# A change to a kernel

A Trainium2 kernel in raw Bass. Each change is traced through the code before it is run; then its result is given, and at the end why.

## The inputs

From the reference program:

~~~python
kernel_name = 'mk_macaron_d1_jaxref_r8_4761d8'
_drawn_inputs = setup_inputs
def setup_inputs(seed: int=0):
    np.random.seed(seed)
    _w = jnp.asarray
    def _L0_attn_setup():
        import jax, jax.numpy as jnp
        import numpy as np
        B, S, D = (2, 256, 256)
        H = 16
        HD = D // H
        key = jax.random.key(seed)
        ks = jax.random.split(key, 6)
        s = 1.0 / np.sqrt(D)
        return {'inputs': jax.random.normal(ks[0], (B, S, D), dtype=jnp.float32), 'w_q': jax.random.normal(ks[1], (D, D), dtype=jnp.float32) * s, 'w_k': jax.random.normal(ks[2], (D, D), dtype=jnp.float32) * s, 'w_v': jax.random.normal(ks[3], (D, D), dtype=jnp.float32) * s, 'w_o': jax.random.normal(ks[4], (D, D), dtype=jnp.float32) * s, 'b_o': jax.random.normal(ks[5], (D,), dtype=jnp.float32) * 0.02}
    _L0_attn_in = _L0_attn_setup()
    def _L0_ffn_setup():
        import jax, jax.numpy as jnp
        import numpy as np
        NUM_EXPERTS = 8
        TOP_K = 2
        key = jax.random.key(seed)
        ks = jax.random.split(key, 5)
        B, L, D, H = (2, 256, 256, 512)
        return {'layer_input': jax.random.normal(ks[0], (B, L, D), jnp.float32), 'router_weight': jax.random.normal(ks[1], (NUM_EXPERTS, D), jnp.float32) * 0.02, 'w_in': jax.random.normal(ks[2], (NUM_EXPERTS, 2 * H, D), jnp.float32) * 0.02, 'w_out': jax.random.normal(ks[3], (NUM_EXPERTS, D, H), jnp.float32) * 0.02, 'bias': jax.random.normal(ks[4], (D,), jnp.float32) * 0.02}
    _L0_ffn_in = _L0_ffn_setup()
    _d = {'L0_attn_inputs': _L0_attn_in['inputs'], 'L0_attn_w_q': _L0_attn_in['w_q'], 'L0_attn_w_k': _L0_attn_in['w_k'], 'L0_attn_w_v': _L0_attn_in['w_v'], 'L0_attn_w_o': _L0_attn_in['w_o'], 'L0_attn_b_o': _L0_attn_in['b_o'], 'L0_ffn_router_weight': _L0_ffn_in['router_weight'], 'L0_ffn_w_in': _L0_ffn_in['w_in'], 'L0_ffn_w_out': _L0_ffn_in['w_out'], 'L0_ffn_bias': _L0_ffn_in['bias']}
    _x0 = _d['L0_attn_inputs']
    _d['L0_attn_inputs'] = jax.random.normal(jax.random.fold_in(jax.random.key(seed), 1), (4, 256, 256), dtype=_x0.dtype)
    del _x0
    return _d
def setup_inputs(seed=0):
    import zlib
    import numpy as np
    out = dict(_drawn_inputs(seed))
    spreads = {}
    factors = {'L0_attn_b_o': 2.732,
     'L0_ffn_router_weight': 3.912,
     'L0_ffn_w_in': 3.387,
     'L0_ffn_w_out': 3.394}
    for name, (base, spread) in spreads.items():
        noise = np.random.default_rng([zlib.crc32(name.encode()), seed]).standard_normal(out[name].shape)
        drawn = base * np.exp(spread * noise) if base else spread * noise
        out[name] = jnp.asarray(drawn.astype(out[name].dtype))
    for name, factor in factors.items():
        out[name] = (out[name] * factor).astype(out[name].dtype)
    return out
~~~

## The kernel

This version passes the check below. Parts that the changes do not touch are left out, as marked.

~~~python
# ... lines 1 to 4 stand in the diff
ACT = mybir.ActivationFunctionType
F32 = mybir.dt.float32
# ... lines 7 to 12 stand in the diff
T = BATCH * SEQ
TILES = T // P
DK = D // P
E, TOPK, H = 8, 2, 512
HK = H // P
HEADS, HD = 16, 16
HPC = P // HD
VW = HD + 1
BLOCKS = (TOPK * T + E * (P - 1)) // P
EVEN, ODD = (BLOCKS + 1) // 2, BLOCKS // 2
PAIRS = TOPK * TILES
NEG = -1.0e30
AHEAD = 4
# ... lines 26 to 31 stand in the diff
        def sb(name, shape, dt=F32):
            return ctx.enter_context(nc.sbuf_tensor(name, shape, dt))
        def sem(name):
            return ctx.enter_context(nc.semaphore(name))
# ... lines 36 to 44 stand in the diff
        ident = sb("ident", [P, P])
        ident_b = sb("ident_b", [P, P], BF16)
        neg_mask = sb("neg_mask", [P, P], BF16)
        before = sb("before", [P, P], F16)
        ones = sb("ones", [P, P], F16)
        col = sb("col", [P, P])
        rev = sb("rev", [P, E])
        block_edge = sb("block_edge", [P, E])
        expert_before = sb("expert_before", [P, E, E])
        block_no = sb("block_no", [P, BLOCKS])
        pair_id = sb("pair_id", [P, PAIRS])
        trash_id = sb("trash_id", [P, BLOCKS])
# ... lines 57 to 64 stand in the diff
        rstd = sb("rstd", [P, TILES])
        logits = sb("logits", [P, TILES, E])
        logits2 = sb("logits2", [P, TILES, E])
        top = sb("top", [P, TOPK, TILES])
        hit = sb("hit", [P, TILES, E])
        first = sb("first", [P, TILES])
# ... lines 71 to 75 left out
        gate = sb("gate", [P, TOPK, TILES])
        over_edge = sb("over_edge", [P, E, E])
        n_blocks = sb("n_blocks", [P, E])
        first_block = sb("first_block", [P, E])
        end_block = sb("end_block", [P, E])
        place = sb("place", [P, TILES, E])
        placed = sb("placed", [P, TOPK, TILES, E])
        slot = sb("slot", [P, PAIRS])
# ... lines 84 to 92 stand in the diff
        scatter_row = sb("scatter_row", [P, BLOCKS], I32)
        gather_row = sb("gather_row", [P, BLOCKS], I32)
# ... lines 95 to 128 stand in the diff
        xnT_in_psum = sem("xnT_in_psum")
        xnT_ready = sem("xnT_ready")
        bias_added = sem("bias_added")
        x_added = sem("x_added")
# ... lines 133 to 137 left out
        ranks_done = sem("ranks_done")
        hot_ready = sem("hot_ready")
        pairs_done = sem("pairs_done")
# ... lines 141 to 147 stand in the diff
        g_done = sem("g_done")
        gT_in_psum = sem("gT_in_psum")
        gT_ready = sem("gT_ready")
# ... lines 151 to 156 stand in the diff
        k_done = sem("k_done")
        q_ready = sem("q_ready")
        k_ready = sem("k_ready")
# ... lines 160 to 171 left out
        o_done = sem("o_done")
        attn_added = sem("attn_added")
        block = ctx.enter_context(nc.Block())
        def after_first(f, j, n):
            return f or not isinstance(j, int) or j >= n
        def bc(ap, axis, shape):
            return ap.unsqueeze(axis).to_broadcast(shape)
        x_rows = x_in.rearrange("b (j p) d -> p (b j) d", p=P)
        out_rows = out.rearrange("b (j p) d -> p (b j) d", p=P)
        xn_rows = xn_dram.rearrange("(i p) d -> p i d", p=P)
# ... lines 182 to 210 stand in the diff
            def then(ins):
                steps[0] += 1
                ins.then_inc(const_step, 1)
                pool.wait_ge(const_step, steps[0])
            def iota(t, pattern, base, mult):
# ... lines 216 to 231 left out
            iota(pair_id[:, :].rearrange("p (k i) -> p k i", k=TOPK), [[T, TOPK], [P, TILES]], 1, 1)
            iota(trash_id[:, :], [[P, BLOCKS]], TOPK * T + 1, 1)
            then(pool.memset(neg_mask[:, :], 0.0))
            select(neg_mask[:, :], [[-1, P]], 0, 1, ALU.is_ge, NEG)
            then(pool.tensor_copy(ident_b[:, :], ident[:, :]))
# ... lines 237 to 248 stand in the diff
                    .then_inc(bias_added, 1)
            def gather(f, j):
                if f or j >= 2:
                    pool.wait_ge(xT_in_psum, f * BLOCKS + max(j - 1, 0))
                pool.indirect_dma_start(out=xb[j % 2][:, :], out_offset=None, in_=xn_dram,
                                        in_offset=bass.IndirectOffsetOnAxis(ap=gather_row[:, j:j + 1], axis=0))\
                    .then_inc(gathered[j % 2], 16)
            def scatter(f, j):
                pool.wait_ge(y_copied, f * BLOCKS + j + 1)
                pool.indirect_dma_start(out=y_dram, in_=y[j % 2][:, :], in_offset=None,
                                        out_offset=bass.IndirectOffsetOnAxis(ap=scatter_row[:, j:j + 1], axis=0))\
# ... lines 260 to 279 stand in the diff
                    if h >= 4:
                        pool.wait_ge(scores_done, b * HEADS + (h - 3))
                    pool.tensor_tensor(k_head[h % 4][:, :], kT[:, h // HPC, :],
                                       head_mask[:, h % HPC:h % HPC + 1].to_broadcast([P, SEQ]), ALU.mult).then_inc(k_head_ready, 1)
            ffn(1)
        @block.scalar
        def _(act):
            def turn_out(phase):
                for pair in range(TILES // 2):
                    act.wait_ge(xnT_in_psum, 4 * phase + pair + 1)
# ... lines 290 to 313 stand in the diff
                copy_xT(f, 0, 0)
                silu(f, 0, 0)
                copy_xT(f, 1, 1)
# ... lines 317 to 322 stand in the diff
                for j in range(PEELED):
                    body(j, j % 2, j // 2)
                with act.Fori(0, LOOPED) as i:
                    for u in range(2):
                        body(i * 2 + (PEELED + u), (PEELED + u) % 2, i + (PEELED + u) // 2)
                for j in range(AFTER, BLOCKS):
# ... lines 329 to 335 stand in the diff
                    .then_inc(v_ready, 1)
            with act.Fori(0, BATCH) as b:
                act.wait_ge(q_done, b + 1)
                act.activation(qT[:, :, :], bank[7][:, :].rearrange("p (k t) -> p k t", k=DK), ACT.Copy,
                               scale=1.0 / SEQ ** 0.5).then_inc(q_ready, 1)
                for t in range(HEADS + 2):
                    if t < HEADS:
                        act.wait_ge(max_done, b * HEADS + (t + 1))
                        if t >= 3:
                            act.wait_ge(probsT_done, b * HEADS + (t - 2))
# ... lines 346 to 349 left out
                    if t >= 2 and t % 2:
                        h = t - 2
                        act.wait_ge(probsT_done, b * HEADS + (h + 1))
                        if h >= 2:
                            act.wait_ge(pv_done, b * HEADS + (h - 1))
                        act.activation(probsT[1][:, :, :], bank[4][:, 0:3 * P].rearrange("p (k t) -> p k t", k=3),
                                       ACT.Copy).then_inc(probsT_odd, 1)
# ... lines 357 to 361 left out
        def _(dve):
            steps = [0]
            def then(ins):
# ... lines 365 to 390 stand in the diff
                    then(dve.tensor_reduce(top[:, k, :], values[:, :, :], AX_X, ALU.max))
                    then(dve.tensor_tensor(hit[:, :, :], values[:, :, :], bc(top[:, k, :], 2, te), ALU.is_equal))
                    then(dve.tensor_tensor(hit[:, :, :], hit[:, :, :], bc(rev[:, :], 1, te), ALU.mult))
                    then(dve.tensor_reduce(first[:, :], hit[:, :, :], AX_X, ALU.max))
                    then(dve.tensor_tensor(choice[:, k, :, :], bc(rev[:, :], 1, te), bc(first[:, :], 2, te), ALU.is_equal))
                    if k == 0:
                        then(dve.scalar_tensor_tensor(logits2[:, :, :], choice[:, 0, :, :], -3.0e38, logits[:, :, :],
# ... lines 398 to 403 stand in the diff
                then(dve.tensor_reduce(n_blocks[:, :], over_edge[:, :, :], AX_X, ALU.add))
                then(dve.tensor_tensor(over_edge[:, :, :], expert_before[:, :, :], bc(n_blocks[:, :], 1, [P, E, E]), ALU.mult))
                then(dve.tensor_reduce(first_block[:, :], over_edge[:, :, :], AX_X, ALU.add))
                then(dve.tensor_tensor(end_block[:, :], first_block[:, :], n_blocks[:, :], ALU.add))
# ... lines 408 to 416 left out
                then(dve.tensor_tensor(blk_hot[:, :, :], bc(blk_i[:, :], 2, [P, PAIRS, BLOCKS]),
                                       bc(block_no[:, :], 1, [P, PAIRS, BLOCKS]), ALU.is_equal))
                then(dve.tensor_tensor(blk_pair[:, :, :], blk_hot[:, :, :], bc(pair_id[:, :], 2, [P, PAIRS, BLOCKS]), ALU.mult))
                dve.tensor_tensor(row_hot[:, :, :], bc(row_i[:, :], 2, [P, PAIRS, P]), bc(col[:, :], 1, [P, PAIRS, P]),
                                  ALU.is_equal).then_inc(hot_ready, 1)
                then(dve.tensor_tensor(past[:, :, :], bc(end_block[:, :], 1, [P, BLOCKS, E]),
# ... lines 423 to 428 stand in the diff
                then(dve.scalar_tensor_tensor(scatter_row[:, :], pair_of[:, :], 1.0, empty[:, :], ALU.subtract, ALU.add))
                then(dve.tensor_scalar(wrap[:, :], pair_of[:, :], T + 0.5, -float(T), ALU.is_gt, ALU.mult))
                then(dve.scalar_tensor_tensor(wrap[:, :], pair_of[:, :], 1.0, wrap[:, :], ALU.subtract, ALU.add))
                dve.tensor_scalar(gather_row[:, :], wrap[:, :], 0.0, None, ALU.max).then_inc(plan_ready, 1)
                dve.wait_ge(e1_ready, f + 1)
                then(dve.tensor_scalar(den[:, :], e1[:, :], 1.0, None, ALU.add))
# ... lines 435 to 477 stand in the diff
                dve.tensor_copy(kT[:, :, :], bank[3][:, :].rearrange("p (k t) -> p k t", k=DK)).then_inc(k_ready, 1)
                for t in range(HEADS + 2):
                    if t < HEADS:
                        dve.wait_ge(scores_done, b * HEADS + (t + 1))
                        if t >= 4:
                            dve.wait_ge(probs_ready, b * HEADS + (t - 3))
# ... lines 484 to 486 left out
                    if t >= 2 and t % 2 == 0:
                        h = t - 2
                        dve.wait_ge(probsT_done, b * HEADS + (h + 1))
                        if h >= 2:
                            dve.wait_ge(pv_done, b * HEADS + (h - 1))
                        dve.tensor_copy(probsT[0][:, :, :], bank[3][:, 0:3 * P].rearrange("p (k t) -> p k t", k=3))\
                            .then_inc(probsT_even, 1)
                dve.wait_ge(pv_done, b * HEADS + HEADS)
                for qt in range(2):
                    cv = bank[5 + qt][:, 0:HEADS * VW].rearrange("p (h w) -> p h w", w=VW)
                    ins = dve.reciprocal(inv_sum[:, qt, :], cv[:, :, HD])
                ins.then_inc(inv_ready, 1)
                dve.wait_ge(inv_ready, b + 1)
                for qt in range(2):
                    cv = bank[5 + qt][:, 0:HEADS * VW].rearrange("p (h w) -> p h w", w=VW)
                    ins = dve.tensor_tensor(ctxv[:, qt, :, :], cv[:, :, 0:HD], bc(inv_sum[:, qt, :], 2, [P, HEADS, HD]),
                                            ALU.mult)
                ins.then_inc(ctx_ready, 1)
                dve.wait_ge(o_done, b + 1)
                rows = x[:, bass.ds(b * 2, 2), :]
# ... lines 507 to 513 stand in the diff
                for pair in range(TILES // 2):
                    pe.wait_ge(xn_ready, TILES * phase + 2 * pair + 2)
                    if pair >= 2:
                        pe.wait_ge(xnT_ready, 4 * phase + pair - 1)
                    for k in range(DK):
                        for i in range(2):
                            at = k * 256 + i * P
                            last = pe.transpose(bank[pair % 2][:, at:at + P], xn[:, 2 * pair + i, k * P:(k + 1) * P],
                                                ident[:, :])
                    last.then_inc(xnT_in_psum, 1)
            def route(f):
                for i in range(TILES):
                    if i % 2 == 0:
                        pe.wait_ge(xnT_ready, 8 * f + i // 2 + 1)
                    for k in range(DK):
                        last = pe.matmul(bank[7][:, i * E:(i + 1) * E], xnT[:, k, i * P:(i + 1) * P], wr[:, k, :],
                                         start=(k == 0), stop=(k == DK - 1))
                last.then_inc(logits_done, 1)
# ... lines 532 to 538 left out
                for i in range(TILES):
                    last = pe.matmul(bank[6][:, 0:E], ones[:, :], chosen[:, i, :], start=(i == 0), stop=(i == TILES - 1))
                last.then_inc(ranks_done, 1)
                pe.wait_ge(hot_ready, f + 1)
                for q in range(PAIRS):
                    last = pe.matmul(bank[7][:, 0:BLOCKS], row_hot[:, q, :], blk_pair[:, q, :], start=(q == 0),
                                     stop=(q == PAIRS - 1))
                last.then_inc(pairs_done, 1)
# ... lines 547 to 553 stand in the diff
            def expert(j):
                return pe.value_load(block_expert[0:1, bass.ds(j, 1)], min_val=0, max_val=E - 1)
# ... lines 556 to 578 stand in the diff
                pe.wait_ge(gT_ready, f * BLOCKS + j + 1)
                if after_first(f, j, 1):
                    pe.wait_ge(y_copied, f * BLOCKS + j)
                for c in range(HK):
                    last = pe.matmul(bank[6][:, 0:D], gT[:, c, :], w_out[:, bass.ds(e, 1), c, :], start=(c == 0),
                                     stop=(c == HK - 1))
                last.then_inc(y_done, 1)
            def ffn(f):
                turn(2 * f)
                if f == 0:
# ... lines 589 to 600 stand in the diff
                    turn_gated(f, j, u)
                    if project_next:
                        project(f, j + 1, 1 - u, 1)
                    if turn_next:
                        turn_block(f, j + 2, u, of_parity + (base[u] + 2))
                    combine(f, j)
                for j in range(PEELED):
                    body(j, j % 2, j // 2)
                with pe.Fori(0, LOOPED) as i:
                    for u in range(2):
# ... lines 611 to 618 stand in the diff
            pe.wait_ge(xnT_ready, 8)
            for t in range(TILES):
                if t >= 3:
                    pe.wait_ge(v_ready, t - 2)
                for k in range(DK):
                    last = pe.matmul(bank[t % 3][:, 0:D], xnT[:, k, t * P:(t + 1) * P], wv[:, k, :], start=(k == 0),
# ... lines 625 to 630 stand in the diff
                        for k in range(DK):
                            last = pe.matmul(to[:, c * SEQ:(c + 1) * SEQ], w[:, k, c * P:(c + 1) * P],
                                             xnT[:, k, bass.ds(b * SEQ, SEQ)], start=(k == 0), stop=(k == DK - 1))
                    last.then_inc(signal, 1)
                pe.wait_ge(q_ready, b + 1)
                for t in range(HEADS + 3):
                    if t < HEADS:
                        c = t // HPC
                        s = bank[t % 3]
                        pe.wait_ge(k_head_ready, b * HEADS + (t + 1))
                        if t >= 3:
                            pe.wait_ge(probs_ready, b * HEADS + (t - 2))
# ... lines 643 to 647 left out
                    if 2 <= t < HEADS + 2:
                        h = t - 2
                        pe.wait_ge(probs_ready, b * HEADS + (h + 1))
                        if h < 2:
                            pe.wait_ge(k_ready, b + 1)
                        if h >= 2:
                            pe.wait_ge(probsT_odd if h % 2 else probsT_even, b * (HEADS // 2) + h // 2)
                        for i in range(3):
                            last = pe.transpose(bank[3 + h % 2][:, i * P:(i + 1) * P], probs[h % 3][:, i, :], ident[:, :])
                        last.then_inc(probsT_done, 1)
                    if t >= 3:
                        h = t - 3
                        pr = probsT[h % 2]
                        if h % 2:
                            pe.wait_ge(probsT_odd, b * (HEADS // 2) + h // 2 + 1)
                        else:
                            pe.wait_ge(probsT_even, b * (HEADS // 2) + h // 2 + 1)
                        at = slice(h * VW, (h + 1) * VW)
# ... lines 666 to 668 left out
                        pe.matmul(bank[6][:, at], pr[:, 2, :], v1, start=False, stop=True).then_inc(pv_done, 1)
                pe.wait_ge(ctx_ready, b + 1)
                for c in range(DK):
                    for qt in range(2):
                        heads = ctxv[:, qt, c * HPC:(c + 1) * HPC, :].rearrange("p h d -> p (h d)")
                        last = pe.transpose(bank[7][:, c * SEQ + qt * P:c * SEQ + (qt + 1) * P], heads, ident[:, :])
                last.then_inc(ctxT_done, 1)
                pe.wait_ge(ctxT_ready, b + 1)
                for qt in range(2):
                    for c in range(DK):
                        last = pe.matmul(bank[5][:, qt * D:(qt + 1) * D], ctxT[:, c, qt * P:(qt + 1) * P], wo[:, c, :],
                                         start=(c == 0), stop=(c == DK - 1))
# ... lines 681 to 687 stand in the diff
        a = np.asarray(inputs[name])
        return np.ascontiguousarray(np.swapaxes(a, -1, -2) if turned else a)
# ... lines 690 to 702 left out
    ins = [nc.dram_tensor(f"in_{n}", a.shape, F32, kind="ExternalInput").ap() for n, a in arrays.items()]
# ... lines 704 to 706 left out
~~~

## The check

Each version is built for the chip and then run in the instruction-level simulator with its race detector on. The run must end, and the outputs must be finite and agree with the reference within bounds. A version can fail by a data race, a semaphore race, a deadlock, NaN or inf, wrong values, a read of memory that it has not written, or a refusal by the build. The simulator fills memory that was never written with NaN and refuses most reads of bytes that still belong to an earlier tile.

## Change 1, to the kernel above

~~~diff
--- before.py
+++ after.py
@@ -1,4 +1,5 @@
 from contextlib import ExitStack
+import numpy as np
 import concourse.bass as bass
 from concourse import mybir
 ALU = mybir.AluOpType
@@ -7,6 +8,7 @@
 F16 = mybir.dt.float16
 BF16 = mybir.dt.bfloat16
 I32 = mybir.dt.int32
+F32R = mybir.dt.float32r
 AX_X = mybir.AxisListType.X
 P = 128
 BATCH, SEQ, D = 4, 256, 256
@@ -26,6 +28,9 @@
 PEELED = 3
 LOOPED = (BLOCKS - 2 - PEELED) // 2
 AFTER = PEELED + 2 * LOOPED
+STAGES = 3
+CONSTS = 20
+TPAIRS = TILES // 2
 EPS = 1e-5
 def build(nc, x_in, wq_in, wk_in, wv_in, wo_in, bo_in, wr_in, win_in, wout_in, bias_in, out):
     with ExitStack() as ctx:
@@ -36,9 +41,56 @@
         bank = [ctx.enter_context(nc.psum_tensor(f"bank{i}", [P, 512], F32)) for i in range(8)]
         xn_dram = nc.dram_tensor("xn_scratch", (T, D), F32, kind="Internal").ap()
         y_dram = nc.dram_tensor("y_scratch", (TOPK * T + BLOCKS * P, D), F32, kind="Internal").ap()
-        w_in = sb("w_in", [P, E, DK, 2 * H])
+        w_hi = sb("w_hi", [P, E, DK, 2 * H], F32R)
+        w_lo = sb("w_lo", [P, E, DK, 2 * H], F32R)
         w_out = sb("w_out", [P, E, HK, D])
-        wq, wk, wv, wo = (sb(n, [P, DK, D]) for n in ("wq", "wk", "wv", "wo"))
+        xT_hi = [sb(f"xT_hi{u}", [P, DK, P], F32R) for u in range(2)]
+        xT_lo = [sb(f"xT_lo{u}", [P, DK, P], F32R) for u in range(2)]
+        arena = sb("arena", [P, 2560 + TOPK * TILES * D])
+        def view(base, at, shape, dt=F32, names="abc"):
+            words = int(np.prod(shape)) * (1 if dt in (F32, I32) else 2) // (1 if dt in (F32, I32) else 4)
+            v = base[:, at:at + words]
+            if dt != F32:
+                v = v.bitcast(dt)
+            if len(shape) > 1:
+                dims = names[:len(shape)]
+                v = v.rearrange(f"p ({' '.join(dims)}) -> p {' '.join(dims)}", **dict(zip(dims[1:], shape[1:])))
+            return v, at + words
+        w_out_words = w_out[:, :, :, :].rearrange("p e c d -> p (e c d)")
+        free_experts = E - 2 * STAGES
+        stage = [view(w_out_words, (free_experts + 2 * i) * HK * D, [DK, 2 * H])[0] for i in range(STAGES)]
+        xn, at = view(arena, 0, [TILES, D])
+        xnT, at = view(arena, at, [DK, T])
+        row_hot, at_hot = view(arena, at, [PAIRS, P], F16)
+        blk_hot, at_hot = view(arena, at_hot, [PAIRS, BLOCKS])
+        blk_pair, at_hot = view(arena, at_hot, [PAIRS, BLOCKS], F16)
+        qT, at = view(arena, at, [DK, SEQ])
+        kT, at = view(arena, at, [DK, SEQ])
+        k_head = [None] * 4
+        for i in range(4):
+            k_head[i], at = view(arena, at, [SEQ])
+        attn_w = [None] * 4
+        at = 0
+        for i in range(4):
+            attn_w[i], at = view(w_out_words, at, [DK, D])
+        wq, wk, wv, wo = attn_w
+        v, at = view(w_out_words, at, [TILES, HEADS, VW])
+        probs, probsT = [None] * 3, [None] * 2
+        for i in range(3):
+            probs[i], at = view(w_out_words, at, [3, P])
+        for i in range(2):
+            probsT[i], at = view(w_out_words, at, [3, P])
+        ctxv, at = view(w_out_words, at, [2, HEADS, HD])
+        ctxT, at = view(w_out_words, at, [DK, SEQ])
+        xb, y = [None] * 2, [None] * 2
+        at = 0
+        for i in range(2):
+            xb[i], at = view(arena, at, [D])
+            y[i], at = view(arena, at, [D])
+        sa, at = view(arena, at, [H])
+        g, at = view(arena, at, [H])
+        gT, at = view(arena, at, [HK, P])
+        y_in, at = view(arena, at, [TOPK, TILES, D])
         wr = sb("wr", [P, DK, E])
         bias_half = sb("bias_half", [P, D])
         bo = sb("bo", [P, D])
@@ -57,8 +109,6 @@
         head_mask = sb("head_mask", [P, HPC])
         minus_half = sb("minus_half", [P, TILES])
         x = sb("x", [P, TILES, D])
-        xn = sb("xn", [P, TILES, D])
-        xnT = sb("xnT", [P, DK, T])
         stats = sb("stats", [P, TILES, 6])
         mv = sb("mv", [P, TILES, 2])
         var_eps = sb("var_eps", [P, TILES])
@@ -84,9 +134,6 @@
         slot_i = sb("slot_i", [P, PAIRS], I32)
         row_i = sb("row_i", [P, PAIRS], I32)
         blk_i = sb("blk_i", [P, PAIRS], I32)
-        row_hot = sb("row_hot", [P, PAIRS, P], F16)
-        blk_hot = sb("blk_hot", [P, PAIRS, BLOCKS])
-        blk_pair = sb("blk_pair", [P, PAIRS, BLOCKS], F16)
         pair_of = sb("pair_of", [P, BLOCKS])
         empty = sb("empty", [P, BLOCKS])
         wrap = sb("wrap", [P, BLOCKS])
@@ -95,34 +142,20 @@
         past = sb("past", [P, BLOCKS, E])
         block_expert_f = sb("block_expert_f", [P, BLOCKS])
         block_expert = sb("block_expert", [P, BLOCKS], I32)
-        xb = [sb(f"xb{u}", [P, D]) for u in range(2)]
-        xT = [sb(f"xT{u}", [P, DK, P]) for u in range(2)]
-        sa = [sb(f"sa{u}", [P, H]) for u in range(2)]
-        g = [sb(f"g{u}", [P, H]) for u in range(2)]
-        gT = sb("gT", [P, HK, P])
-        y = [sb(f"y{u}", [P, D]) for u in range(2)]
-        y_in = sb("y_in", [P, TOPK, TILES, D])
-        qT = sb("qT", [P, DK, SEQ])
-        kT = sb("kT", [P, DK, SEQ])
-        k_head = [sb(f"k_head{u}", [P, SEQ]) for u in range(4)]
-        v = sb("v", [P, TILES, HEADS, VW])
         neg_max = [sb(f"neg_max{u}", [P, 2]) for u in range(4)]
-        probs = [sb(f"probs{u}", [P, 3, P]) for u in range(3)]
-        probsT = [sb(f"probsT{u}", [P, 3, P]) for u in range(2)]
         inv_sum = sb("inv_sum", [P, 2, HEADS])
-        ctxv = sb("ctxv", [P, 2, HEADS, HD])
-        ctxT = sb("ctxT", [P, DK, SEQ])
-        x_loaded = [sem(f"x_loaded{i}") for i in range(2)]
+        x_loaded = [sem(f"x_loaded{i}") for i in range(TPAIRS)]
         small_loaded = sem("small_loaded")
         attn_w_loaded = sem("attn_w_loaded")
-        win_loaded = sem("win_loaded")
+        stage_loaded = [sem(f"stage_loaded{i}") for i in range(STAGES)]
+        w_hi_ready = sem("w_hi_ready")
+        w_lo_front = sem("w_lo_front")
+        w_lo_back = sem("w_lo_back")
+        wout_loaded = sem("wout_loaded")
         xn_stored = sem("xn_stored")
-        y_loaded = sem("y_loaded")
+        y_loaded = [sem(f"y_loaded{i}") for i in range(TPAIRS)]
         out_stored = sem("out_stored")
         const_step = sem("const_step")
-        const_ready = sem("const_ready")
-        stats_done = sem("stats_done")
-        mv_done = sem("mv_done")
         var_ready = sem("var_ready")
         rstd_ready = sem("rstd_ready")
         xn_ready = sem("xn_ready")
@@ -141,7 +174,8 @@
         plan_ready = sem("plan_ready")
         gathered = [sem(f"gathered{u}") for u in range(2)]
         xT_in_psum = sem("xT_in_psum")
-        xT_ready = sem("xT_ready")
+        xT_hi_ready = sem("xT_hi_ready")
+        xT_lo_ready = sem("xT_lo_ready")
         a_done = sem("a_done")
         b_done = sem("b_done")
         silu_done = sem("silu_done")
@@ -151,6 +185,7 @@
         y_done = sem("y_done")
         y_copied = sem("y_copied")
         scattered = [sem(f"scattered{u}") for u in range(2)]
+        ones_ready = sem("ones_ready")
         v_done = sem("v_done")
         v_ready = sem("v_ready")
         q_done = sem("q_done")
@@ -182,29 +217,48 @@
         y_rows = y_dram[0:TOPK * T, :].rearrange("(k i p) d -> p k i d", p=P, k=TOPK)
         @block.sync
         def _(sp):
-            for half in range(2):
-                rows = slice(half * TILES // 2, (half + 1) * TILES // 2)
-                sp.dma_start(x[:, rows, :], x_rows[:, rows, :]).then_inc(x_loaded[half], 16)
+            for i in range(TPAIRS):
+                rows = slice(2 * i, 2 * i + 2)
+                sp.dma_start(x[:, rows, :], x_rows[:, rows, :]).then_inc(x_loaded[i], 16)
             sp.dma_start(wr[:, :, :], wr_in.rearrange("(k p) e -> p k e", p=P)).then_inc(small_loaded, 16)
             sp.dma_start(bias_half[:, :], bias_in.partition_broadcast(P)).then_inc(small_loaded, 16)
             sp.dma_start(bo[:, :], bo_in.partition_broadcast(P)).then_inc(small_loaded, 16)
+            def load_w_out(first, last):
+                sp.dma_start(w_out[:, first:last, :, :],
+                             wout_in[first:last].rearrange("e (k p) n -> p (e k) n", p=P)).then_inc(wout_loaded, 16)
+            def split(e):
+                sp.wait_ge(w_hi_ready, e + 1)
+                sp.wait_ge(w_lo_front, e + 1)
+                sp.wait_ge(w_lo_back, e + 1)
             for e in range(E):
-                sp.dma_start(w_in[:, e, :, :], win_in[e].rearrange("(k p) n -> p k n", p=P)).then_inc(win_loaded, 16)
-                sp.dma_start(w_out[:, e, :, :], wout_in[e].rearrange("(k p) n -> p k n", p=P)).then_inc(win_loaded, 16)
-            for dst, src in ((wq, wq_in), (wk, wk_in), (wv, wv_in), (wo, wo_in)):
-                sp.dma_start(dst[:, :, :], src.rearrange("(k p) n -> p k n", p=P)).then_inc(attn_w_loaded, 16)
+                if e >= STAGES:
+                    split(e - STAGES)
+                sp.dma_start(stage[e % STAGES][:, :, :], win_in[e].rearrange("(k p) n -> p k n", p=P))\
+                    .then_inc(stage_loaded[e % STAGES], 16)
+            load_w_out(0, free_experts)
+            for e in range(E - STAGES, E):
+                split(e)
+                at = free_experts + 2 * (e % STAGES)
+                load_w_out(at, at + 2)
             for f in range(2):
-                sp.wait_ge(xn_ready, TILES * (2 * f + 1))
-                sp.dma_start(xn_rows, xn[:, :, :]).then_inc(xn_stored, 16)
+                if f == 0:
+                    sp.wait_ge(y_done, BLOCKS)
+                    for dst, src in ((wq, wq_in), (wk, wk_in), (wv, wv_in), (wo, wo_in)):
+                        sp.dma_start(dst[:, :, :], src.rearrange("(k p) n -> p k n", p=P)).then_inc(attn_w_loaded, 16)
+                else:
+                    sp.wait_ge(o_done, BATCH)
+                    for e in range(0, E, 2):
+                        load_w_out(e, e + 2)
                 sp.wait_ge(scattered[0], 16 * EVEN * (f + 1))
                 sp.wait_ge(scattered[1], 16 * ODD * (f + 1))
-                for i in range(0, TILES, 2):
+                for i in range(TPAIRS):
                     for k in range(TOPK):
-                        sp.dma_start(y_in[:, k, i:i + 2, :], y_rows[:, k, i:i + 2, :]).then_inc(y_loaded, 16)
+                        sp.dma_start(y_in[:, k, 2 * i:2 * i + 2, :], y_rows[:, k, 2 * i:2 * i + 2, :])\
+                            .then_inc(y_loaded[i], 16)
             for i in range(0, TILES, 2):
                 sp.wait_ge(x_added, TILES + i + 2)
                 sp.dma_start(out_rows[:, i:i + 2, :], x[:, i:i + 2, :]).then_inc(out_stored, 16)
-            sp.wait_ge(out_stored, 16 * TILES // 2)
+            sp.wait_ge(out_stored, 16 * TPAIRS)
         @block.gpsimd
         def _(pool):
             steps = [0]
@@ -237,12 +291,18 @@
             then(pool.memset(head_mask[:, :], 1.0))
             select(head_mask[:, :], [[-HD, HPC]], 0, 1, ALU.is_ge, 0.0)
             select(head_mask[:, :], [[HD, HPC]], HD - 1, -1, ALU.is_ge, 0.0)
-            pool.memset(v[:, :, :, HD:VW], 1.0).then_inc(const_ready, 1)
+            assert steps[0] == CONSTS
             pool.wait_ge(small_loaded, 48)
             then(pool.tensor_scalar(bias_half[:, :], bias_half[:, :], 0.5, None, ALU.mult))
             def inverse_root(phase):
-                pool.wait_ge(var_ready, phase + 1)
-                pool.tensor_tensor(rstd[:, :], var_eps[:, :], minus_half[:, :], ALU.pow).then_inc(rstd_ready, 1)
+                for i in range(TPAIRS):
+                    pool.wait_ge(var_ready, TPAIRS * phase + i + 1)
+                    two = slice(2 * i, 2 * i + 2)
+                    pool.tensor_tensor(rstd[:, two], var_eps[:, two], minus_half[:, two], ALU.pow).then_inc(rstd_ready, 1)
+            def split_back(e):
+                pool.wait_ge(w_hi_ready, e + 1)
+                pool.tensor_tensor(w_lo[:, e, 1, :], stage[e % STAGES][:, 1, :], w_hi[:, e, 1, :].bitcast(F32),
+                                   ALU.subtract).then_inc(w_lo_back, 1)
             def add_bias(phase, b):
                 pool.wait_ge(xn_ready, TILES * (phase + 1))
                 pool.tensor_tensor(x[:, :, :], x[:, :, :], bc(b[:, :], 1, [P, TILES, D]), ALU.add)\
@@ -260,20 +320,27 @@
                     .then_inc(scattered[j % 2], 16)
             def ffn(f):
                 inverse_root(2 * f)
-                add_bias(2 * f, bias_half)
+                if f == 0:
+                    for e in range(E):
+                        split_back(e)
                 pool.wait_ge(plan_ready, f + 1)
                 pool.wait_ge(xn_stored, 16 * (f + 1))
                 if f:
-                    pool.wait_ge(y_loaded, 16 * TILES * f)
+                    for i in range(TPAIRS):
+                        pool.wait_ge(y_loaded[i], 16 * TOPK)
                 for j in range(AHEAD):
                     gather(f, j)
                 for j in range(BLOCKS):
                     if j + AHEAD < BLOCKS:
                         gather(f, j + AHEAD)
                     scatter(f, j)
+                    if j == 2:
+                        add_bias(2 * f, bias_half)
             ffn(0)
             inverse_root(1)
             add_bias(1, bo)
+            pool.wait_ge(attn_w_loaded, 64)
+            pool.memset(v[:, :, :, HD:VW], 1.0).then_inc(ones_ready, 1)
             with pool.Fori(0, BATCH) as b:
                 pool.wait_ge(k_ready, b + 1)
                 for h in range(HEADS):
@@ -290,24 +357,40 @@
                     act.activation(xnT[:, :, pair * 256:(pair + 1) * 256],
                                    bank[pair % 2][:, :].rearrange("p (k t) -> p k t", k=DK), ACT.Copy)\
                         .then_inc(xnT_ready, 1)
+            def split_front(e):
+                act.wait_ge(stage_loaded[e % STAGES], 16 * (e // STAGES + 1))
+                act.activation(w_hi[:, e, :, :], stage[e % STAGES][:, :, :], ACT.Copy).then_inc(w_hi_ready, 1)
             def copy_xT(f, j, u):
                 act.wait_ge(xT_in_psum, f * BLOCKS + j + 1)
                 if after_first(f, j, 2):
                     act.wait_ge(b_done, f * BLOCKS + j - 1)
-                act.activation(xT[u][:, :, :], bank[5][:, 0:D].rearrange("p (k t) -> p k t", k=DK), ACT.Copy)\
-                    .then_inc(xT_ready, 1)
+                act.activation(xT_hi[u][:, :, :], bank[5][:, 0:D].rearrange("p (k t) -> p k t", k=DK), ACT.Copy)\
+                    .then_inc(xT_hi_ready, 1)
             def silu(f, j, u):
                 act.wait_ge(a_done, f * BLOCKS + j + 1)
-                if after_first(f, j, 2):
-                    act.wait_ge(g_done, f * BLOCKS + j - 1)
-                act.activation(sa[u][:, :], bank[u][:, :], ACT.Silu).then_inc(silu_done, 1)
+                if after_first(f, j, 1):
+                    act.wait_ge(g_done, f * BLOCKS + j)
+                act.activation(sa[:, :], bank[u][:, :], ACT.Silu).then_inc(silu_done, 1)
+            def copy_gT(f, j):
+                act.wait_ge(gT_in_psum, f * BLOCKS + j + 1)
+                if after_first(f, j, 1):
+                    act.wait_ge(y_done, f * BLOCKS + j)
+                act.activation(gT[:, :, :], bank[4][:, :].rearrange("p (c t) -> p c t", c=HK), ACT.Copy)\
+                    .then_inc(gT_ready, 1)
             def copy_y(f, j, u, scatters_before):
                 act.wait_ge(y_done, f * BLOCKS + j + 1)
                 if not isinstance(scatters_before, int) or scatters_before:
                     act.wait_ge(scattered[u], scatters_before * 16)
                 act.activation(y[u][:, :], bank[6][:, 0:D], ACT.Copy).then_inc(y_copied, 1)
             def ffn(f):
+                if f == 0:
+                    split_front(0)
                 turn_out(2 * f)
+                act.wait_ge(xn_ready, TILES * (2 * f + 1))
+                act.dma_start(xn_rows, xn[:, :, :]).then_inc(xn_stored, 16)
+                if f == 0:
+                    for e in range(1, E):
+                        split_front(e)
                 act.wait_ge(gap_ready, f + 1)
                 act.activation(e1[:, :], gap[:, :], ACT.Exp).then_inc(e1_ready, 1)
                 base = (EVEN * f, ODD * f)
@@ -317,6 +400,7 @@
                 def body(j, u, of_parity, silu_next=True, copy_next=True):
                     if silu_next:
                         silu(f, j + 1, 1 - u)
+                    copy_gT(f, j)
                     if copy_next:
                         copy_xT(f, j + 2, u)
                     copy_y(f, j, u, of_parity + base[u])
@@ -329,7 +413,6 @@
                     body(j, j % 2, j // 2, j + 1 < BLOCKS, j + 2 < BLOCKS)
             ffn(0)
             turn_out(1)
-            act.wait_ge(const_ready, 1)
             for t in range(TILES):
                 act.wait_ge(v_done, t + 1)
                 act.activation(v[:, t, :, 0:HD], bank[t % 3][:, 0:D].rearrange("p (h d) -> p h d", h=HEADS), ACT.Copy)\
@@ -365,26 +448,40 @@
                 steps[0] += 1
                 ins.then_inc(route_step, 1)
                 dve.wait_ge(route_step, steps[0])
-            def normalise(phase):
-                for i in range(TILES):
-                    if phase == 0 and i % (TILES // 2) == 0:
-                        dve.wait_ge(x_loaded[i // (TILES // 2)], 16)
-                    last = dve.bn_stats(stats[:, i, :], x[:, i, :])
-                last.then_inc(stats_done, 1)
-                dve.wait_ge(stats_done, phase + 1)
-                for i in range(TILES):
-                    last = dve.bn_aggr(mv[:, i, :], stats[:, i, :])
-                last.then_inc(mv_done, 1)
-                dve.wait_ge(mv_done, phase + 1)
-                dve.tensor_scalar(var_eps[:, :], mv[:, :, 1], EPS, None, ALU.add).then_inc(var_ready, 1)
-                dve.wait_ge(rstd_ready, phase + 1)
-                if phase:
-                    dve.wait_ge(xnT_in_psum, 4 * phase)
-                for i in range(TILES):
-                    dve.tensor_scalar(xn[:, i, :], x[:, i, :], mv[:, i, 0:1], rstd[:, i:i + 1], ALU.subtract, ALU.mult)\
+            def measure(phase, i):
+                two = slice(2 * i, 2 * i + 2)
+                if phase == 0:
+                    dve.wait_ge(x_loaded[i], 16)
+                dve.bn_stats(stats[:, 2 * i, :], x[:, 2 * i, :])
+                then(dve.bn_stats(stats[:, 2 * i + 1, :], x[:, 2 * i + 1, :]))
+                dve.bn_aggr(mv[:, 2 * i, :], stats[:, 2 * i, :])
+                then(dve.bn_aggr(mv[:, 2 * i + 1, :], stats[:, 2 * i + 1, :]))
+                dve.tensor_scalar(var_eps[:, two], mv[:, two, 1], EPS, None, ALU.add).then_inc(var_ready, 1)
+            def scale(phase, i):
+                dve.wait_ge(rstd_ready, TPAIRS * phase + i + 1)
+                for t in (2 * i, 2 * i + 1):
+                    dve.tensor_scalar(xn[:, t, :], x[:, t, :], mv[:, t, 0:1], rstd[:, t:t + 1], ALU.subtract, ALU.mult)\
                         .then_inc(xn_ready, 1)
+            def normalise(phase, before=None):
+                for i in range(TPAIRS + 1):
+                    if i < TPAIRS:
+                        if before:
+                            before(i)
+                        measure(phase, i)
+                    if i >= 1 and phase != 1:
+                        scale(phase, i - 1)
+                if phase == 1:
+                    for i in range(TPAIRS):
+                        scale(phase, i)
+            def split_low(e):
+                dve.wait_ge(w_hi_ready, e + 1)
+                dve.tensor_tensor(w_lo[:, e, 0, :], stage[e % STAGES][:, 0, :], w_hi[:, e, 0, :].bitcast(F32),
+                                  ALU.subtract).then_inc(w_lo_front, 1)
             def route(f):
                 te = [P, TILES, E]
+                if f == 0:
+                    split_low(0)
+                    split_low(1)
                 dve.wait_ge(logits_done, f + 1)
                 then(dve.tensor_copy(logits[:, :, :], bank[7][:, 0:TILES * E].rearrange("p (i e) -> p i e", e=E)))
                 for k, values in enumerate((logits, logits2)):
@@ -398,6 +495,8 @@
                                                       ALU.mult, ALU.add))
                 dve.tensor_tensor(chosen[:, :, :], choice[:, 0, :, :], choice[:, 1, :, :], ALU.add).then_inc(chosen_ready, 1)
                 dve.tensor_tensor(gap[:, :], top[:, 1, :], top[:, 0, :], ALU.subtract).then_inc(gap_ready, 1)
+                if f == 0:
+                    split_low(2)
                 dve.wait_ge(ranks_done, f + 1)
                 then(dve.tensor_tensor(over_edge[:, :, :], bc(bank[6][:, 0:E], 2, [P, E, E]),
                                        bc(block_edge[:, :], 1, [P, E, E]), ALU.is_gt))
@@ -423,6 +522,8 @@
                                        bc(block_no[:, :], 2, [P, BLOCKS, E]), ALU.is_le))
                 then(dve.tensor_reduce(block_expert_f[:, :], past[:, :, :], AX_X, ALU.add))
                 then(dve.tensor_scalar(block_expert[:, :], block_expert_f[:, :], float(E - 1), None, ALU.min))
+                if f == 0:
+                    split_low(3)
                 dve.wait_ge(pairs_done, f + 1)
                 then(dve.tensor_copy(pair_of[:, :], bank[7][:, 0:BLOCKS]))
                 then(dve.scalar_tensor_tensor(empty[:, :], pair_of[:, :], 0.0, trash_id[:, :], ALU.is_equal, ALU.mult))
@@ -435,43 +536,53 @@
                 then(dve.reciprocal(den[:, :], den[:, :]))
                 then(dve.tensor_scalar(gate[:, 0, :], den[:, :], 0.5, None, ALU.mult))
                 then(dve.tensor_tensor(gate[:, 1, :], gate[:, 0, :], e1[:, :], ALU.mult))
+            def copy_xT_low(f, j, u):
+                dve.wait_ge(xT_hi_ready, f * BLOCKS + j + 1)
+                if after_first(f, j, 2):
+                    dve.wait_ge(b_done, f * BLOCKS + j - 1)
+                dve.tensor_tensor(xT_lo[u][:, :, :], bank[5][:, 0:D].rearrange("p (k t) -> p k t", k=DK),
+                                  xT_hi[u][:, :, :].bitcast(F32), ALU.subtract).then_inc(xT_lo_ready, 1)
             def gated(f, j, u):
                 dve.wait_ge(b_done, f * BLOCKS + j + 1)
                 dve.wait_ge(silu_done, f * BLOCKS + j + 1)
-                if after_first(f, j, 2):
-                    dve.wait_ge(gT_in_psum, f * BLOCKS + j - 1)
-                dve.tensor_tensor(g[u][:, :], sa[u][:, :], bank[2 + u][:, :], ALU.mult).then_inc(g_done, 1)
-            def copy_gT(f, j):
-                dve.wait_ge(gT_in_psum, f * BLOCKS + j + 1)
                 if after_first(f, j, 1):
-                    dve.wait_ge(y_done, f * BLOCKS + j)
-                dve.tensor_copy(gT[:, :, :], bank[4][:, :].rearrange("p (c t) -> p c t", c=HK)).then_inc(gT_ready, 1)
+                    dve.wait_ge(gT_in_psum, f * BLOCKS + j)
+                dve.tensor_tensor(g[:, :], sa[:, :], bank[2 + u][:, :], ALU.mult).then_inc(g_done, 1)
+            def add_rows(f, i):
+                dve.wait_ge(y_loaded[i], 16 * TOPK * (f + 1))
+                for k in range(TOPK):
+                    for t in (2 * i, 2 * i + 1):
+                        ins = dve.scalar_tensor_tensor(x[:, t, :], y_in[:, k, t, :], gate[:, k, t:t + 1], x[:, t, :],
+                                                       ALU.mult, ALU.add)
+                        if k == TOPK - 1:
+                            ins.then_inc(x_added, 1)
+                    if k == 0:
+                        then(ins)
+                dve.wait_ge(x_added, TILES * f + 2 * i + 2)
             def ffn(f):
-                normalise(2 * f)
                 route(f)
+                copy_xT_low(f, 0, 0)
+                copy_xT_low(f, 1, 1)
                 gated(f, 0, 0)
+                def body(j, u, gate_next=True, copy_next=True):
+                    if copy_next:
+                        copy_xT_low(f, j + 2, u)
+                    if gate_next:
+                        gated(f, j + 1, 1 - u)
                 for j in range(PEELED):
-                    copy_gT(f, j)
-                    gated(f, j + 1, 1 - j % 2)
+                    if f == 0:
+                        for e in range(4 + 2 * j, min(6 + 2 * j, E)):
+                            split_low(e)
+                    body(j, j % 2)
                 with dve.Fori(0, LOOPED) as i:
-                    for u in range(PEELED, PEELED + 2):
-                        copy_gT(f, i * 2 + u)
-                        gated(f, i * 2 + (u + 1), 1 - u % 2)
+                    for u in range(2):
+                        body(i * 2 + (PEELED + u), (PEELED + u) % 2)
                 for j in range(AFTER, BLOCKS):
-                    copy_gT(f, j)
-                    if j + 1 < BLOCKS:
-                        gated(f, j + 1, 1 - j % 2)
+                    body(j, j % 2, j + 1 < BLOCKS, j + 2 < BLOCKS)
                 dve.wait_ge(bias_added, 2 * f + 1)
-                dve.wait_ge(y_loaded, 16 * TILES * (f + 1))
-                for i in range(TILES):
-                    then(dve.scalar_tensor_tensor(x[:, i, :], y_in[:, 0, i, :], gate[:, 0, i:i + 1], x[:, i, :],
-                                                  ALU.mult, ALU.add))
-                    ins = dve.scalar_tensor_tensor(x[:, i, :], y_in[:, 1, i, :], gate[:, 1, i:i + 1], x[:, i, :],
-                                                   ALU.mult, ALU.add)
-                    ins.then_inc(x_added, 1)
-                dve.wait_ge(x_added, TILES * (f + 1))
+            normalise(0)
             ffn(0)
-            normalise(1)
+            normalise(1, before=lambda i: add_rows(0, i))
             dve.wait_ge(bias_added, 2)
             with dve.Fori(0, BATCH) as b:
                 dve.wait_ge(k_done, b + 1)
@@ -507,7 +618,10 @@
                 dve.tensor_tensor(rows, rows, bank[5][:, :].rearrange("p (q d) -> p q d", q=2), ALU.add)\
                     .then_inc(attn_added, 1)
             dve.wait_ge(attn_added, BATCH)
+            normalise(2)
             ffn(1)
+            for i in range(TPAIRS):
+                add_rows(1, i)
         @block.tensor
         def _(pe):
             def turn(phase):
@@ -547,7 +661,7 @@
             def turn_block(f, j, u, gathers):
                 pe.wait_ge(gathered[u], gathers * 16)
                 if after_first(f, j, 1):
-                    pe.wait_ge(xT_ready, f * BLOCKS + j)
+                    pe.wait_ge(xT_lo_ready, f * BLOCKS + j)
                 for k in range(DK):
                     last = pe.transpose(bank[5][:, k * P:(k + 1) * P], xb[u][:, k * P:(k + 1) * P], ident[:, :])
                 last.then_inc(xT_in_psum, 1)
@@ -556,23 +670,26 @@
             def project(f, j, u, half):
                 e = expert(j)
                 if half == 0:
-                    pe.wait_ge(xT_ready, f * BLOCKS + j + 1)
+                    pe.wait_ge(xT_lo_ready, f * BLOCKS + j + 1)
+                    if f == 0:
+                        pe.wait_ge(w_lo_front, e + 1)
+                        pe.wait_ge(w_lo_back, e + 1)
                     if after_first(f, j, 2):
                         pe.wait_ge(silu_done, f * BLOCKS + j - 1)
-                else:
-                    if after_first(f, j, 2):
-                        pe.wait_ge(g_done, f * BLOCKS + j - 1)
-                for k in range(DK):
-                    last = pe.matmul(bank[2 * half + u][:, :], xT[u][:, k, :],
-                                     w_in[:, bass.ds(e, 1), k, half * H:(half + 1) * H],
-                                     start=(k == 0), stop=(k == DK - 1))
+                elif after_first(f, j, 2):
+                    pe.wait_ge(g_done, f * BLOCKS + j - 1)
+                parts = [(k, tok, wts) for tok, wts in ((xT_hi, w_hi), (xT_lo, w_hi), (xT_hi, w_lo)) for k in range(DK)]
+                for n, (k, tok, wts) in enumerate(parts):
+                    last = pe.matmul(bank[2 * half + u][:, :], tok[u][:, k, :],
+                                     wts[:, bass.ds(e, 1), k, half * H:(half + 1) * H],
+                                     start=(n == 0), stop=(n == len(parts) - 1))
                 last.then_inc(b_done if half else a_done, 1)
             def turn_gated(f, j, u):
                 pe.wait_ge(g_done, f * BLOCKS + j + 1)
                 if after_first(f, j, 1):
                     pe.wait_ge(gT_ready, f * BLOCKS + j)
                 for c in range(HK):
-                    last = pe.transpose(bank[4][:, c * P:(c + 1) * P], g[u][:, c * P:(c + 1) * P], ident[:, :])
+                    last = pe.transpose(bank[4][:, c * P:(c + 1) * P], g[:, c * P:(c + 1) * P], ident[:, :])
                 last.then_inc(gT_in_psum, 1)
             def combine(f, j):
                 e = expert(j)
@@ -589,12 +706,12 @@
                     pe.wait_ge(small_loaded, 48)
                 route(f)
                 pe.wait_ge(plan_ready, f + 1)
-                pe.wait_ge(win_loaded, 32 * E)
                 base = (EVEN * f, ODD * f)
                 turn_block(f, 0, 0, base[0] + 1)
                 project(f, 0, 0, 0)
                 project(f, 0, 0, 1)
                 turn_block(f, 1, 1, base[1] + 1)
+                pe.wait_ge(wout_loaded, 16 * (1 + STAGES) + 16 * f * E // 2)
                 def body(j, u, of_parity, project_next=True, turn_next=True):
                     if project_next:
                         project(f, j + 1, 1 - u, 0)
@@ -611,8 +728,7 @@
                         body(i * 2 + (PEELED + u), (PEELED + u) % 2, i + (PEELED + u) // 2)
                 for j in range(AFTER, BLOCKS):
                     body(j, j % 2, j // 2, j + 1 < BLOCKS, j + 2 < BLOCKS)
-            pe.wait_ge(const_step, 2)
-            pe.wait_ge(const_ready, 1)
+            pe.wait_ge(const_step, CONSTS)
             ffn(0)
             turn(1)
             pe.wait_ge(attn_w_loaded, 64)
@@ -625,6 +741,7 @@
                                      stop=(k == DK - 1))
                 last.then_inc(v_done, 1)
             pe.wait_ge(v_ready, TILES)
+            pe.wait_ge(ones_ready, 1)
             with pe.Fori(0, BATCH) as b:
                 for w, to, signal in ((wq, bank[7], q_done), (wk, bank[3], k_done)):
                     for c in range(DK):
@@ -681,7 +798,6 @@
                 last.then_inc(o_done, 1)
             ffn(1)
 def kernel(**inputs):
-    import numpy as np
     import concourse.bacc as bacc
     from concourse.bass_utils import run_bass_kernel_spmd
     def lay(name, turned=False):
~~~

### Trace

1. The hunks in order.
- Constants: `F32R`, `STAGES = 3`, `CONSTS = 20`, `TPAIRS = 4`. TILES is 8, PAIRS 16, BLOCKS 3064 // 128 = 23.
- Buffers: `w_in` becomes `w_hi` and `w_lo`; `xT` becomes `xT_hi` and `xT_lo`; `arena` and `w_out_words` carry views for xn, xnT, row_hot, xb, y, y_in, stage, the attention weights and others; `sa` and `g` become single.
- Semaphores: `x_loaded` and `y_loaded` per pair, `stage_loaded` x3, `w_hi_ready`, `w_lo_front`, `w_lo_back`, `wout_loaded`, `ones_ready`.
- SP: staged weight loads with `split(e)`, later reloads of `w_out`; the xn store moves away.
- Pool: `split_back`, a paired `inverse_root`, a later `add_bias`, the ones memset of `v` moved.
- ACT: `split_front`, xn store, `copy_gT`, single `sa`.
- DVE: `measure`/`scale`, `split_low` at scattered places, `copy_xT_low`, `add_rows`.
- PE: three-part `project` into banks 0 to 3, new waits on `xT_lo_ready`, `w_lo_*`, `wout_loaded`, `CONSTS`.

2. Do the views fit? In `arena` of 2560 + 4096 = 6656 words: xn 0–2048, xnT to 4096, row_hot (16·128 halves) to 5120, blk_hot (16·23) to 5488, blk_pair to 5672; qT, kT and k_head run 4096 to 6144; xb and y 0–1024, sa to 1536, g to 2048, gT to 2560, y_in to 6656. Each fits. `stage[i]` begins at (2 + 2i)·1024 words and has 2·1024 words, so stages 0, 1, 2 cover experts 2–3, 4–5, 6–7 of `w_out`.

3. Does SBUF hold it? In bytes per partition: w_hi and w_lo 131072, w_out 32768, xT parts 4096, arena 26624, x 8192, making 202752. wr 64 and the two biases 2048 give 204864. The constants ident to col 2048, rev to trash_id 568, head_mask and minus_half 64 give 207544. stats to rstd 320, logits to first 864 give 208728. Lines 71–75 are left out; with their used names at natural shapes (choice 512, chosen 128, gap, e1, den 32 each) 736 gives 209464. gate to placed 1184, the slot group 256, the block tables 1380, neg_max and inv_sum 160 give 212444. The Trainium skill's SBUF page puts the usable size at about 208 KiB, which is 212992. The total is a few hundred bytes below; it appears to fit, narrowly, apart from unseen padding.

4. Do new operands break an engine rule? `split_back` on Pool reads stage and w_hi, both SBUF, and writes SBUF. `copy_xT_low` on DVE has one PSUM input, bank 5, and one SBUF input. All start at partition 0. The number of `then` calls behind `assert steps[0] == CONSTS` cannot be counted, since lines 216–231 are left out.

5. Early DVE work. `measure(0, i)` waits `x_loaded[i]` at 16, each its own semaphore. `var_ready` reaches 1 to 4, Pool answers each with `rstd_ready`, and `scale(0, i-1)` waits for i. For i = 0: stats columns 0 and 1, then var_eps 0–1; for i = 3: columns 6–7. Pool's pow touches only the two columns announced, so it meets no DVE write. xn_ready reaches 8, PE turns four pairs into banks 0 and 1, ACT brings `xnT_ready` to 4.

6. Now the weight split, with numbers. SP issues e = 0, 1, 2 at once. For e = 3 to 7 it runs `split(e - STAGES)`, which waits for `w_hi_ready`, `w_lo_front` and `w_lo_back` at e − 2. Required `w_lo_front`: 1 for e = 3, 2 for e = 4, 3 for e = 5, 4 for e = 6, 5 for e = 7. ACT's `split_front(e)` waits `stage_loaded[e % 3]` at 16·(e // 3 + 1); for e = 7 that is `stage_loaded[1]` at 48, the third load into stage 1. Bytes are safe: a stage is overwritten only after all three readers have counted.

7. Who raises `w_lo_front`? Only `split_low`. In `route(0)` DVE runs `split_low(0)`, `split_low(1)`, then waits `logits_done`; PE needs only `xnT_ready` and wr there, and ACT has finished `turn_out(0)`, so that passes. After `gap_ready` comes `split_low(2)`, raising the count to 3; SP then loads e = 5. After `block_expert` comes `split_low(3)`, raising it to 4; SP loads e = 6 once `w_hi_ready` and `w_lo_back` are at 4, which ACT and Pool supply.

8. Can the fifth increment come? The next call is in `ffn(0)`: `for e in range(4 + 2 * j, min(6 + 2 * j, E))` with j = 0, so `split_low(4)`. Before it on DVE stand the rest of `route(0)`, two `copy_xT_low` and `gated(f, 0, 0)`. The rest of `route(0)` holds `dve.wait_ge(e1_ready, f + 1)`, that is `e1_ready` at 1.

9. What raises `e1_ready`? ACT's `act.activation(e1[:, :], gap[:, :], ACT.Exp).then_inc(e1_ready, 1)`. In ACT's `ffn(0)` this stands after `for e in range(1, E): split_front(e)`, so after `split_front(7)`. That call waits for the load of e = 7; SP issues this load only after `sp.wait_ge(w_lo_front, 5)`; the fifth increment is `split_low(4)`, behind DVE's wait for `e1_ready`. The cycle is ACT → SP → DVE → ACT. Every queue handles its waits in program order, so no schedule leaves it.

10. Might some other path open the cycle? `w_lo_front` has no other increment in the diff, and the left-out passing lines cannot name this new semaphore. Even with `e1_ready` set aside, `copy_xT_low(0, 0, 0)` waits `xT_hi_ready`, raised by ACT's `copy_xT`, also after `split_front(7)`. It needs Pool's gather too, and Pool stands in `split_back(7)`, waiting `w_hi_ready` at 8. So a second cycle lies behind the first.

11. Is something worse met earlier? Pool gathers into `xb`, which shares bytes with xn, start after `split_back(7)`, so they never begin. `row_hot` and `blk_pair` lie above xnT, and no live view shares them yet. The xn store on ACT waits `xn_ready` 8. PE's `wait_ge(w_lo_front, e + 1)` lies in `project`, which is never reached since `gathered` stays at 0. No race shows before the stop.

12. Weighing. The tight space sum and the unseen `CONSTS` count are possible build refusals without evidence. The cycle among ACT, SP and DVE at expert 7 is certain from the printed lines and comes in the first FFN. Forecast: the run stops with SP at `w_lo_front` 5, ACT at `stage_loaded[1]` 48 and DVE at `e1_ready` 1, a deadlock.

Verdict before the run: it deadlocks (chance of passing: 3 in 100).

### Result

The version deadlocked.

~~~text
DeadlockException: Deadlock detected!
simulate(): machine quiescent with 20 timeline(s) still parked — deadlock:
  core 0 I-1212: parked on SemWait { wait: SyncWait { sync_type: semaphore, id: 131, ant_name: Some("e1_ready"), wait_mode: sem_ge_imm, wait_value: Some(1), wait_reg: None }, receive_overhead_ns: 7 }
  core 0 I-1807: parked on SemWait { wait: SyncWait { sync_type: semaphore, id: 136, ant_name: Some("gathered0"), wait_mode: sem_ge_imm, wait_value: Some(16), wait_reg: None }, receive_overhead_ns: 29 }
  core 0 I-206: parked on SemWait { wait: SyncWait { sync_type: semaphore, id: 109, ant_name: Some("w_hi_ready"), wait_mode: sem_ge_imm, wait_value: Some(8), wait_reg: None }, receive_overhead_ns: 35 }
[cut]
~~~

## Trying a fix

Steps 8 to 10 found it: I-1212 is DVE at `e1_ready` 1, I-1807 PE at `gathered0` 16, I-206 Pool in `split_back(7)` at `w_hi_ready` 8; SP's and ACT's lines are cut. `split_low(4)` to `(7)` must precede DVE's waits on ACT's later work; moving only `Exp` leaves step 10's cycle.

~~~diff
--- before.py
+++ after.py
@@ -532,4 +532,7 @@
                 then(dve.scalar_tensor_tensor(wrap[:, :], pair_of[:, :], 1.0, wrap[:, :], ALU.subtract, ALU.add))
                 dve.tensor_scalar(gather_row[:, :], wrap[:, :], 0.0, None, ALU.max).then_inc(plan_ready, 1)
+                if f == 0:
+                    for e in range(4, E):
+                        split_low(e)
                 dve.wait_ge(e1_ready, f + 1)
                 then(dve.tensor_scalar(den[:, :], e1[:, :], 1.0, None, ALU.add))
@@ -571,7 +574,4 @@
                         gated(f, j + 1, 1 - u)
                 for j in range(PEELED):
-                    if f == 0:
-                        for e in range(4 + 2 * j, min(6 + 2 * j, E)):
-                            split_low(e)
                     body(j, j % 2)
                 with dve.Fori(0, LOOPED) as i:
~~~

With `w_lo_front` reaching 5 before `e1_ready` is awaited, SP can load expert 7, ACT can finish `split_front(7)` and Pool `split_back(7)`. The total stays 8 increments, in expert order, and each stage still waits for all its readers. No buffer grows. The pipeline with single `sa` and `g` traces without a cycle. The risk left is a race between arena views or `w_out` views that the stop hid, or the precision of the split product. Chance of passing: 85 in 100.

The patched version passed the check.

The run confirms that all eight splits now complete and that nothing the stop hid breaks the check; the patched version was not run on a chip. It cures the fault and gives up interleaving `split_low(4)` to `(7)` with the first blocks. The "must precede" of the try is too strict: only `split_low(4)` has to stand before the `e1_ready` wait; the other three need only precede `body(0, 0)`, as long as block 0 belongs to one of experts 0 to 4, since `project(0, 0, 0, 0)` waits for `w_lo_front` at `e + 1` and `copy_xT_low(0, 1, 1)` depends on it.

## Why change 1 failed

A refill of a reused buffer needs the last increment of its readers, so that increment may not stand behind work that waits for the refill. The rule comes from the queues' program order. Before the change no weight load waited: each expert had its own bytes in `w_in`, and PE waited `win_loaded` at `32 * E`.

The code holds a further cycle, which the patch also closes and no run shows alone: PE waits `wout_loaded` at 64, which needs `w_lo_front` 8, while `split_low(6)` followed `body(0, 0)`, itself waiting on PE.

A chip would hang too: the Trainium skill's hang page lists unsatisfiable semaphore waits as a cause. No chip run is shown.

The trace in hindsight. The forecast before the first run was right. Steps 6 to 9 decided it. Step 10's second cycle, through `xT_hi_ready`, is real in the failing version; the patched version lacks it, since `split_low(4)` no longer follows that wait. The trace missed the later cycle through `wout_loaded` 64. Recounting gives the same 212444 bytes, with a few hundred spare; the sizes of names in left-out lines were assumed. That the simulator ran settles the doubts in steps 3 and 4: the build accepted the space and `assert steps[0] == CONSTS` held.

To carry over. When a change stages loads through a few reused buffers, list for each refill the increments it needs and find the instruction giving the last one. Then check that no wait before that instruction, on its own queue, depends on the refill.
